# A change to a kernel

A Trainium2 kernel in Tile for eight cores. Each change is traced through the code before it is run; then its result is given, and at the end why.

## The inputs

From the reference program:

~~~python
kernel_name = 'mk_macaron_d2_jaxref_r8_038523'
~~~

The reference program's inputs, by name, type and shape, before any split over the cores:

~~~text
L0_attn_x: bfloat16 [16, 512, 128]
L0_attn_qkv_w: bfloat16 [128, 128]
L0_attn_temp: bfloat16 [16, 1]
L0_attn_out_w: bfloat16 [128, 128]
L0_attn_out_b: bfloat16 [128]
L0_ffn_W1: bfloat16 [4, 128, 512]
L0_ffn_b1: bfloat16 [4, 512]
L0_ffn_W2: bfloat16 [4, 512, 128]
L0_ffn_b2: bfloat16 [4, 128]
L0_ffn_Wg: bfloat16 [128, 4]
L0_ffn_bg: bfloat16 [4]
L1_attn_w_qkv: bfloat16 [128, 384]
L1_attn_w_proj: bfloat16 [128, 128]
L1_attn_b_proj: bfloat16 [128]
L1_ffn_expert_sel: bfloat16 [32, 128]
L1_ffn_keys: bfloat16 [32, 128, 64]
L1_ffn_values: bfloat16 [32, 64, 128]
~~~

## The kernel

This version passes the check below.

~~~python
import ml_dtypes
import numpy as np
from concourse import mybir
F32 = mybir.dt.float32
BF = mybir.dt.bfloat16
OP = mybir.AluOpType
ACT = mybir.ActivationFunctionType
AX = mybir.AxisListType
N = 512
T = 4
NB = 2
H = 16
HD = 8
def input_shard_spec():
    return {"L0_attn_x": (("core_a", "core_b", "hbm"), None, None)}
def _consts():
    c = np.arange(128)
    d = c % HD
    theta = 1.0 / 10000.0 ** (np.arange(0, HD, 2, dtype=np.float32) / HD) * 3.0
    ang = np.arange(N, dtype=np.float32)[None, :] * theta[d // 2][:, None].astype(np.float32)
    cos, sin = np.cos(ang), np.sin(ang)
    ident = np.eye(128)
    mean = np.full((128, 128), 1.0 / 128)
    ones = np.ones((128, 128))
    sel = (c[:, None] // HD == np.arange(H)[None, :]).astype(np.float32)
    km = ((c[:, None] // HD) % 4 == np.arange(4)[None, :]).astype(np.float32)
    return np.concatenate([ident, mean, ones, sel, km, cos, sin], axis=1).astype(ml_dtypes.bfloat16)
def kernel(tc, ins, outs):
    nc = tc.nc
    V, S, G, P = nc.vector, nc.scalar, nc.gpsimd, nc.tensor
    out = outs[0]
    ins = {k: v[tuple(slice(None) for _ in v.shape)] for k, v in ins.items()}
    carr = _consts()
    cdram = nc.inline_tensor(carr, name="mk_consts")
    from contextlib import ExitStack
    with ExitStack() as es:
        pool = lambda name, bufs, **k: es.enter_context(tc.tile_pool(name=name, bufs=bufs, **k))
        import concourse.bass as bass
        W = pool("w", 1)
        X = pool("x", 1)
        wk = pool("wk", 2)
        wk3 = pool("wk3", 3)
        big = pool("big", 2)
        hp = pool("hp", 6)
        pp = pool("pp", 3)
        dr = pool("dr", 2, space=bass.MemoryType.DRAM)
        psS = pool("psS", 2, space=bass.MemoryType.PSUM)
        psY = pool("psY", 2, space=bass.MemoryType.PSUM)
        psH = pool("psH", 2, space=bass.MemoryType.PSUM)
        xv = ins["L0_attn_x"]
        xb = []
        for b in range(NB):
            t = X.tile([128, T, 128], BF, name=f"xin{b}")
            nc.sync.dma_start(out=t[:], in_=xv[b].rearrange("(t p) d -> p t d", p=128))
            xb.append(t)
        cst = W.tile([128, carr.shape[1]], BF, name="cst")
        nc.scalar.dma_start(out=cst[:], in_=cdram[:, :])
        ident, cmean, ones = cst[:, 0:128], cst[:, 128:256], cst[:, 256:384]
        selm, km = cst[:, 384:400], cst[:, 400:404]
        cosT, sinT = cst[:, 404:916], cst[:, 916:1428]
        wg = W.tile([128, 4], BF, name="wg")
        nc.sync.dma_start(out=wg[:], in_=ins["L0_ffn_Wg"][:, :])
        bg = W.tile([128, 4], BF, name="bg")
        nc.sync.dma_start(out=bg[:], in_=ins["L0_ffn_bg"].partition_broadcast(128))
        w1 = W.tile([128, 4, 512], BF, name="w1")
        nc.sync.dma_start(out=w1[:], in_=ins["L0_ffn_W1"].rearrange("e d f -> d e f"))
        b1b = W.tile([128, 16], BF, name="b1b")
        nc.scalar.dma_start(out=b1b[:], in_=ins["L0_ffn_b1"].rearrange("e (c p) -> p (e c)", p=128))
        b1 = W.tile([128, 16], F32, name="b1")
        V.tensor_copy(b1[:], b1b[:])
        w2 = W.tile([128, 16, 128], BF, name="w2")
        nc.sync.dma_start(out=w2[:], in_=ins["L0_ffn_W2"].rearrange("e (c p) d -> p (e c) d", p=128))
        b2 = W.tile([128, 4, 128], BF, name="b2")
        nc.scalar.dma_start(out=b2[:], in_=ins["L0_ffn_b2"].partition_broadcast(128))
        qkvo = W.tile([128, 2, 128], BF, name="qkvo")
        nc.scalar.dma_start(out=qkvo[:, 0, :], in_=ins["L0_attn_qkv_w"][:, :])
        nc.scalar.dma_start(out=qkvo[:, 1, :], in_=ins["L0_attn_out_w"][:, :])
        obb = W.tile([128, 2, 128], BF, name="obb")
        nc.scalar.dma_start(out=obb[:, 0, :], in_=ins["L0_attn_out_b"].partition_broadcast(128))
        nc.scalar.dma_start(out=obb[:, 1, :], in_=ins["L1_attn_b_proj"].partition_broadcast(128))
        temp = W.tile([128, 16], BF, name="temp")
        nc.scalar.dma_start(out=temp[:], in_=ins["L0_attn_temp"].rearrange("h o -> (h o)").partition_broadcast(128))
        esel = W.tile([32, 128], BF, name="esel")
        nc.scalar.dma_start(out=esel[:], in_=ins["L1_ffn_expert_sel"][:, :])
        keys = W.tile([128, 16, 2, 64], BF, name="keys")
        for h in range(2):
            nc.sync.dma_start(
                out=keys[:, :, h, :],
                in_=ins["L1_ffn_keys"][16 * h : 16 * h + 16].rearrange("c d f -> d c f"),
            )
        vals = W.tile([128, 16, 128], BF, name="vals")
        for h in range(2):
            nc.sync.dma_start(
                out=vals[64 * h : 64 * h + 64, :, :],
                in_=ins["L1_ffn_values"][16 * h : 16 * h + 16].rearrange("c f d -> f c d"),
            )
        wqkv = W.tile([128, 3, 128], BF, name="wqkv")
        nc.scalar.dma_start(out=wqkv[:], in_=ins["L1_attn_w_qkv"].rearrange("c (s o) -> c s o", s=3))
        wproj = W.tile([128, 128], BF, name="wproj")
        nc.scalar.dma_start(out=wproj[:], in_=ins["L1_attn_w_proj"][:, :])
        mhalf = W.tile([128, T], F32, name="mhalf")
        G.memset(mhalf[:], -0.5)
        zeros = W.tile([128, 512], BF, name="zeros")
        G.memset(zeros[:], 0.0)
        vaug = []
        for b in range(NB):
            t = X.tile([128, T, H, 32], BF, name=f"vaug{b}")
            G.memset(t[:], 0.0)
            G.memset(t[:, :, :, 8:9], 1.0)
            vaug.append(t)
        wqr = W.tile([128, 2, 128], BF, name="wqr")
        for s in range(2):
            src = wqkv[:, s, :].rearrange("c (i two) -> c i two", two=2)
            dst = wqr[:, s, :].rearrange("c (i two) -> c i two", two=2)
            G.tensor_scalar(dst[:, :, 0:1], src[:, :, 1:2], -1.0, None, OP.mult)
            G.tensor_copy(dst[:, :, 1:2], src[:, :, 0:1])
        wT = W.tile([128, 2, 128], BF, name="wT")
        tp = psH.tile([128, 2, 128], BF, name="h")
        for i in range(2):
            P.transpose(tp[:, i, :], qkvo[:, i, :], ident)
        V.tensor_copy(wT[:], tp[:])
        eselT = W.tile([128, 32], BF, name="eselT")
        tp = psH.tile([128, 32], BF, name="h")
        P.transpose(tp[:], esel[:], ident[0:32, 0:32])
        V.tensor_copy(eselT[:], tp[:])
        selt0 = W.tile([128, 16], F32, name="selt0")
        V.tensor_tensor(selt0[:], selm, temp[:], OP.mult)
        xcur = list(xb)
        xf = [X.tile([128, T, 128], F32, name=f"xf{b}") for b in range(NB)]
        def layernorm(b):
            x = xcur[b]
            st = wk.tile([128, T, 6], F32, name=f"st{b}")
            mv = wk.tile([128, T, 2], F32, name=f"mv{b}")
            for t in range(T):
                V.bn_stats(st[:, t, :], x[:, t, :])
                V.bn_aggr(mv[:, t, :], st[:, t, :])
            ve = wk.tile([128, T], F32, name=f"ve{b}")
            G.tensor_scalar(ve[:], mv[:, :, 1], 1e-5, None, OP.add)
            rs = wk.tile([128, T], F32, name=f"rs{b}")
            G.tensor_tensor(rs[:], ve[:], mhalf[:], OP.pow)
            xn = wk.tile([128, T, 128], BF, name=f"xn{b}")
            for t in range(T):
                V.tensor_scalar(xn[:, t, :], x[:, t, :], mv[:, t, 0:1], rs[:, t : t + 1], OP.subtract, OP.mult)
            tp = psH.tile([128, T, 128], BF, name="h")
            for t in range(T):
                P.transpose(tp[:, t, :], xn[:, t, :], ident)
            xnT = wk.tile([128, T, 128], BF, name=f"xnT{b}")
            V.tensor_copy(xnT[:], tp[:])
            return xnT
        def ffn0(b):
            xnT = layernorm(b)
            lg = psH.tile([128, T, 4], F32, name="h")
            for t in range(T):
                P.matmul(lg[:, t, :], xnT[:, t, :], wg[:], start=True, stop=True)
            lgs = wk.tile([128, T, 4], F32, name=f"lgs{b}")
            V.tensor_tensor(lgs[:], lg[:], bg[:].unsqueeze(1).broadcast_to([128, T, 4]), OP.add)
            mx = wk.tile([128, T], F32, name=f"mx{b}")
            V.tensor_reduce(mx[:], lgs[:], AX.X, OP.max)
            oh = wk.tile([128, T, 4], F32, name=f"oh{b}")
            V.tensor_tensor(oh[:], lgs[:], mx[:].unsqueeze(2).broadcast_to([128, T, 4]), OP.is_ge)
            V.tensor_scalar(oh[:], oh[:], 0.5, None, OP.mult)
            x = xcur[b]
            xo = xf[b]
            for e in range(4):
                hs = []
                for c in range(4):
                    hps = psS.tile([128, 512], F32, name="s")
                    P.matmul(hps[:], w1[:, e, c * 128 : (c + 1) * 128], xnT[:], start=True, stop=True)
                    hT = hp.tile([128, 512], BF, name="hT")
                    S.activation(hT[:], hps[:], ACT.Gelu, bias=b1[:, e * 4 + c : e * 4 + c + 1])
                    hs.append(hT)
                y = psY.tile([128, T, 128], F32, name="y")
                P.matmul(y[:], cmean, b2[:, e, :].unsqueeze(1).broadcast_to([128, T, 128]), start=True, stop=False,
                         skip_group_check=True)
                for c in range(4):
                    for t in range(T):
                        P.matmul(y[:, t, :], hs[c][:, t * 128 : (t + 1) * 128], w2[:, e * 4 + c, :],
                                 start=False, stop=(c == 3), skip_group_check=True)
                src = x if e == 0 else xo
                for t in range(T):
                    V.scalar_tensor_tensor(xo[:, t, :], y[:, t, :], oh[:, t, e : e + 1], src[:, t, :], OP.mult, OP.add)
            xcur[b] = xo
        def attn0(b):
            xnT = layernorm(b)
            x = xcur[b]
            G.tensor_tensor(x[:], x[:], obb[:, 0, :].unsqueeze(1).broadcast_to([128, T, 128]), OP.add)
            wTp = psS.tile([128, 512], F32, name="s")
            P.matmul(wTp[:], wT[:, 0, :], xnT[:], start=True, stop=True)
            wtk = psY.tile([128, T, 128], F32, name="y")
            for t in range(T):
                P.matmul(wtk[:, t, :], xnT[:, t, :], wT[:, 0, :], start=True, stop=True)
            w2T = wk.tile([128, T, 128], BF, name="w2T")
            nrm = wk.tile([128, 1], F32, name="nrm")
            S.activation(w2T[:], wTp[:], ACT.Square, accum_out=nrm[:])
            w2k = wk.tile([128, T, 128], BF, name="w2k")
            S.activation(w2k[:], wtk[:], ACT.Square)
            inv = wk.tile([128, 1], F32, name="inv")
            V.tensor_scalar(inv[:], nrm[:], 1e-24, None, OP.max)
            V.reciprocal(inv[:], inv[:])
            selt = wk.tile([128, 16], BF, name="selt")
            V.tensor_scalar(selt[:], selt0[:], inv[:], None, OP.mult)
            sp = psH.tile([128, T, 16], F32, name="h")
            for t in range(T):
                P.matmul(sp[:, t, :], w2T[:, t, :], selt[:], start=True, stop=True)
            smx = wk.tile([128, T], F32, name="smx")
            V.tensor_reduce(smx[:], sp[:], AX.X, OP.max)
            sd = wk.tile([128, T, 16], F32, name="sd")
            V.tensor_tensor(sd[:], sp[:], smx[:].unsqueeze(2).broadcast_to([128, T, 16]), OP.subtract)
            th = wk.tile([128, T, 16], F32, name="th")
            S.activation(th[:], sd[:], ACT.Tanh, scale=0.5)
            nu = wk.tile([128, T, 16], F32, name="nu")
            V.tensor_scalar(nu[:], th[:], 1.0, None, OP.add)
            de = wk.tile([128, T, 16], F32, name="de")
            V.tensor_scalar(de[:], th[:], -1.0, 1.0, OP.mult, OP.add)
            V.reciprocal(de[:], de[:])
            V.tensor_tensor(nu[:], nu[:], de[:], OP.mult)
            sm = wk.tile([128, T], F32, name="sm")
            V.tensor_reduce(sm[:], nu[:], AX.X, OP.add)
            V.reciprocal(sm[:], sm[:])
            pi = wk.tile([128, T, 16], BF, name="pi")
            V.tensor_tensor(pi[:], nu[:], sm[:].unsqueeze(2).broadcast_to([128, T, 16]), OP.mult)
            dp = psH.tile([128, 2, 16], F32, name="h")
            for i in range(2):
                for t in range(T):
                    P.matmul(dp[:, i, :], w2k[:, t, :] if i == 0 else ones, pi[:, t, :], start=(t == 0), stop=(t == T - 1))
            dsel = wk.tile([128, 2], F32, name="dsel")
            junk = wk.tile([128, 2, 16], F32, name="junk")
            for i in range(2):
                V.scalar_tensor_tensor(junk[:, i, :], dp[:, i, :], 1.0, selm, OP.mult, OP.mult, accum_out=dsel[:, i : i + 1])
            att = wk.tile([128, 2], F32, name="att")
            V.tensor_scalar(att[:, 0:1], dsel[:, 1:2], 1e-8, None, OP.add)
            V.tensor_tensor(att[:, 1:2], att[:, 0:1], dsel[:, 0:1], OP.add)
            V.reciprocal(att[:, 1:2], att[:, 1:2])
            V.scalar_tensor_tensor(att[:, 0:1], att[:, 0:1], -1.0, att[:, 1:2], OP.mult, OP.mult)
            wo = wk.tile([128, 128], BF, name="wo")
            V.tensor_scalar(wo[:], wT[:, 1, :], att[:, 0:1], None, OP.mult)
            ot = wk.tile([128, T, 128], BF, name="ot")
            V.tensor_tensor(
                ot[:].rearrange("p t (h d) -> p (t h) d", d=HD),
                wtk[:].rearrange("p t (h d) -> p (t h) d", d=HD),
                pi[:].rearrange("p t h -> p (t h)").unsqueeze(2).broadcast_to([128, T * 16, HD]),
                OP.mult,
            )
            tp = psH.tile([128, T, 128], BF, name="h")
            for t in range(T):
                P.transpose(tp[:, t, :], ot[:, t, :], ident)
            oT = wk.tile([128, T, 128], BF, name="oT")
            V.tensor_copy(oT[:], tp[:])
            y = psY.tile([128, T, 128], F32, name="y")
            for t in range(T):
                P.matmul(y[:, t, :], oT[:, t, :], wo[:], start=True, stop=True)
            V.tensor_tensor(x[:], y[:], x[:], OP.add)
        def ffn1(b, xo=None):
            xnT = layernorm(b)
            x = xcur[b]
            lg = psH.tile([128, T, 32], F32, name="h")
            for t in range(T):
                P.matmul(lg[:, t, :], xnT[:, t, :], eselT[:], start=True, stop=True)
            lgs = wk.tile([128, T, 32], F32, name="lg1")
            V.tensor_copy(lgs[:], lg[:])
            th = wk.tile([128, T, 32], F32, name="th1")
            S.activation(th[:], lg[:], ACT.Tanh, scale=0.5)
            m8 = wk.tile([128, T, 8], F32, name="m8")
            for t in range(T):
                V.max(m8[:, t, :], lgs[:, t, :])
            V.tensor_scalar(th[:], th[:], 1.0, 0.25, OP.add, OP.mult)
            V.tensor_tensor(lgs[:], lgs[:], m8[:, :, 3:4].broadcast_to([128, T, 32]), OP.is_ge)
            g = wk.tile([128, T, 32], BF, name="g")
            V.tensor_tensor(g[:], th[:], lgs[:], OP.mult)
            gp = psH.tile([32, T, 128], BF, name="h")
            for t in range(T):
                P.transpose(gp[:, t, :], g[:, t, :], ident)
            gT = wk.tile([32, 512], BF, name="gT")
            V.tensor_copy(gT[:], gp[:])
            gd = dr.tile([32, 512], BF, name="gd")
            nc.sync.dma_start(out=gd[:], in_=gT[:])
            gbc = big.tile([128, 16, 512], BF, name="gbc")
            for q in range(4):
                for h in range(2):
                    nc.sync.dma_start(
                        out=gbc[64 * h : 64 * h + 64, 4 * q : 4 * q + 4, :],
                        in_=gd[16 * h + 4 * q : 16 * h + 4 * q + 4, :].partition_broadcast(64),
                    )
            y = psY.tile([128, T, 128], F32, name="y")
            P.matmul(y[:], cmean, zeros[:], start=True, stop=False, skip_group_check=True)
            for c in range(16):
                hps = psH.tile([128, 512], F32, name="h")
                P.matmul(hps[:], keys[:, c, :, :], xnT[:], start=True, stop=True)
                hg = hp.tile([128, 512], BF, name="hT")
                V.scalar_tensor_tensor(hg[:], hps[:], 0.0, gbc[:, c, :], OP.max, OP.mult)
                for t in range(T):
                    P.matmul(y[:, t, :], hg[:, t * 128 : (t + 1) * 128], vals[:, c, :],
                             start=False, stop=(c == 15), skip_group_check=True)
            V.tensor_tensor((x if xo is None else xo)[:], y[:], x[:], OP.add)
        def attn1(b):
            xnT = layernorm(b)
            x = xcur[b]
            G.tensor_tensor(x[:], x[:], obb[:, 1, :].unsqueeze(1).broadcast_to([128, T, 128]), OP.add)
            rot = []
            for s in range(2):
                qp = psH.tile([128, 512], F32, name="h")
                P.matmul(qp[:], wqkv[:, s, :], xnT[:], start=True, stop=True)
                t1 = wk.tile([128, 512], BF, name="rt1")
                V.tensor_tensor(t1[:], qp[:], cosT, OP.mult)
                qp = psH.tile([128, 512], F32, name="h")
                P.matmul(qp[:], wqr[:, s, :], xnT[:], start=True, stop=True)
                t2 = wk.tile([128, 512], BF, name="rt2")
                V.tensor_tensor(t2[:], qp[:], sinT, OP.mult)
                r = wk.tile([128, 512], BF, name=f"rot{s}")
                V.tensor_tensor(r[:], t1[:], t2[:], OP.add)
                rot.append(r)
            k4 = wk.tile([128, 4, 512], BF, name="k4")
            for m in range(4):
                V.tensor_scalar(k4[:, m, :], rot[1][:], km[:, m : m + 1], None, OP.mult)
            vp = psH.tile([128, T, 128], F32, name="h")
            for t in range(T):
                P.matmul(vp[:, t, :], xnT[:, t, :], wqkv[:, 2, :], start=True, stop=True)
            va = vaug[b]
            for t in range(T):
                V.tensor_copy(va[:, t, :, 0:8], vp[:, t, :].rearrange("p (h d) -> p h d", d=HD))
            osb = wk.tile([128, 4, 512], BF, name="osb")
            for m in range(4):
                o = psY.tile([128, 512], F32, name="y")
                for kt in range(T):
                    ps = []
                    for jj in range(2):
                        s = psS.tile([128, 2, 512], F32, name="s")
                        for j2 in range(2):
                            j = 2 * jj + j2
                            P.matmul(s[:, j2, :], k4[32 * j : 32 * j + 32, m, kt * 128 : (kt + 1) * 128],
                                     rot[0][32 * j : 32 * j + 32, :], start=True, stop=True)
                        pe = pp.tile([128, 2, 512], BF, name="pe")
                        S.activation(pe[:], s[:], ACT.Exp, scale=float(HD) ** -0.5)
                        ps.append(pe)
                    for j in range(4):
                        P.matmul(o[32 * j : 32 * j + 32, :], va[:, kt, 4 * j + m, :], ps[j // 2][:, j % 2, :],
                                 start=(kt == 0), stop=(kt == T - 1))
                V.tensor_copy(osb[:, m, :], o[:])
            on = wk.tile([128, T, 128], BF, name="on")
            for t in range(T):
                tp = psH.tile([128, 4, 4, 32], BF, name="h")
                for m in range(4):
                    P.transpose(tp[:, m, :, :], osb[:, m, t * 128 : (t + 1) * 128], ident)
                rc = wk.tile([128, 4, 4], F32, name="rc")
                V.reciprocal(rc[:], tp[:, :, :, 8])
                V.tensor_tensor(
                    on[:, t, :].rearrange("p (j m d) -> p m j d", m=4, d=HD),
                    tp[:, :, :, 0:8],
                    rc[:].unsqueeze(3).broadcast_to([128, 4, 4, HD]),
                    OP.mult,
                )
            tp = psH.tile([128, T, 128], BF, name="h")
            for t in range(T):
                P.transpose(tp[:, t, :], on[:, t, :], ident)
            oT = wk.tile([128, T, 128], BF, name="oT")
            V.tensor_copy(oT[:], tp[:])
            y = psY.tile([128, T, 128], F32, name="y")
            for t in range(T):
                P.matmul(y[:, t, :], oT[:, t, :], wproj[:], start=True, stop=True)
            V.tensor_tensor(x[:], y[:], x[:], OP.add)
        mine = X.tile([128, NB, T, 128], BF, name="mine")
        every = X.tile([128, 8, NB * T * 128], BF, name="every")
        for b in range(NB):
            ffn0(b)
        for b in range(NB):
            attn0(b)
        for b in range(NB):
            ffn0(b)
        ffn1(0)
        attn1(0)
        ffn1(1)
        attn1(1)
        ffn1(0, mine[:, 0, :, :])
        ffn1(1, mine[:, 1, :, :])
        with tc.collective(replica_groups=[list(range(8))], shared_outs=[every[:]], sems=1) as cc:
            (recv,) = cc.sems
            inc = cc.remote_dma_broadcast_einops(
                every[:], mine[:].rearrange("p b t d -> p (b t d)"), remote_sem=recv, repeat="R p f -> S p R f"
            )
            cc.wait_inc(recv, inc, acquire=[every[:]])
        for r in range(8):
            nc.sync.dma_start(
                out=out[2 * r : 2 * r + 2].rearrange("b (t p) d -> p (b t) d", p=128),
                in_=every[:, r, :].rearrange("p (k d) -> p k d", d=128),
            )
~~~

## The check

Each version is built for the chip and then run in the instruction-level simulator with its race detector on. The run must end, and the outputs must be finite and agree with the reference within bounds. A version can fail by a data race, a semaphore race, a deadlock, NaN or inf, wrong values, a read of memory that it has not written, or a refusal by the build. The simulator fills memory that was never written with NaN and refuses most reads of bytes that still belong to an earlier tile. Tile gives a tile its slot at its first write; tiles of one tag take their slots in the order in which the code first writes them, while other ready work may be reordered; a deadlock over slots is found when the kernel is built.

## Change 1, to the kernel above

~~~diff
--- before.py
+++ after.py
@@ -11,6 +11,8 @@
 NB = 2
 H = 16
 HD = 8
+OFFSET = 8.0
+CK = 404
 def input_shard_spec():
     return {"L0_attn_x": (("core_a", "core_b", "hbm"), None, None)}
 def _consts():
@@ -40,48 +42,49 @@
         X = pool("x", 1)
         wk = pool("wk", 2)
         wk3 = pool("wk3", 3)
-        big = pool("big", 2)
-        hp = pool("hp", 6)
-        pp = pool("pp", 3)
+        big = pool("big", 3)
+        hp = pool("hp", 4)
+        pp = pool("pp", 6)
         dr = pool("dr", 2, space=bass.MemoryType.DRAM)
         psS = pool("psS", 2, space=bass.MemoryType.PSUM)
         psY = pool("psY", 2, space=bass.MemoryType.PSUM)
         psH = pool("psH", 2, space=bass.MemoryType.PSUM)
         xv = ins["L0_attn_x"]
-        xb = []
-        for b in range(NB):
-            t = X.tile([128, T, 128], BF, name=f"xin{b}")
-            nc.sync.dma_start(out=t[:], in_=xv[b].rearrange("(t p) d -> p t d", p=128))
-            xb.append(t)
-        cst = W.tile([128, carr.shape[1]], BF, name="cst")
-        nc.scalar.dma_start(out=cst[:], in_=cdram[:, :])
+        xb = [X.tile([128, T, 128], BF, name=f"xin{b}") for b in range(NB)]
+        def ldx(b):
+            nc.sync.dma_start(out=xb[b][:], in_=xv[b].rearrange("(t p) d -> p t d", p=128))
+        ldx(0)
+        cst = W.tile([128, CK], BF, name="cst")
+        nc.scalar.dma_start(out=cst[:], in_=cdram[:, 0:CK])
         ident, cmean, ones = cst[:, 0:128], cst[:, 128:256], cst[:, 256:384]
         selm, km = cst[:, 384:400], cst[:, 400:404]
-        cosT, sinT = cst[:, 404:916], cst[:, 916:1428]
         wg = W.tile([128, 4], BF, name="wg")
-        nc.sync.dma_start(out=wg[:], in_=ins["L0_ffn_Wg"][:, :])
+        nc.sync.dma_start(out=wg[:], in_=ins["L0_ffn_Wg"])
+        w1 = W.tile([128, 4, 512], BF, name="w1")
+        w1v = ins["L0_ffn_W1"].rearrange("e d f -> d e f")
+        nc.sync.dma_start(out=w1[:, 0:1, :], in_=w1v[:, 0:1, :])
+        b1r = W.tile([16, 128], BF, name="b1r")
+        nc.scalar.dma_start(out=b1r[:], in_=ins["L0_ffn_b1"].rearrange("e (c p) -> (e c) p", p=128))
         bg = W.tile([128, 4], BF, name="bg")
-        nc.sync.dma_start(out=bg[:], in_=ins["L0_ffn_bg"].partition_broadcast(128))
-        w1 = W.tile([128, 4, 512], BF, name="w1")
-        nc.sync.dma_start(out=w1[:], in_=ins["L0_ffn_W1"].rearrange("e d f -> d e f"))
-        b1b = W.tile([128, 16], BF, name="b1b")
-        nc.scalar.dma_start(out=b1b[:], in_=ins["L0_ffn_b1"].rearrange("e (c p) -> p (e c)", p=128))
-        b1 = W.tile([128, 16], F32, name="b1")
-        V.tensor_copy(b1[:], b1b[:])
+        nc.scalar.dma_start(out=bg[:], in_=ins["L0_ffn_bg"].partition_broadcast(128))
+        ldx(1)
+        nc.sync.dma_start(out=w1[:, 1:4, :], in_=w1v[:, 1:4, :])
         w2 = W.tile([128, 16, 128], BF, name="w2")
-        nc.sync.dma_start(out=w2[:], in_=ins["L0_ffn_W2"].rearrange("e (c p) d -> p (e c) d", p=128))
+        w2v = ins["L0_ffn_W2"].rearrange("e (c p) d -> p (e c) d", p=128)
+        nc.sync.dma_start(out=w2[:, 0:8, :], in_=w2v[:, 0:8, :])
         b2 = W.tile([128, 4, 128], BF, name="b2")
         nc.scalar.dma_start(out=b2[:], in_=ins["L0_ffn_b2"].partition_broadcast(128))
+        nc.sync.dma_start(out=w2[:, 8:16, :], in_=w2v[:, 8:16, :])
         qkvo = W.tile([128, 2, 128], BF, name="qkvo")
-        nc.scalar.dma_start(out=qkvo[:, 0, :], in_=ins["L0_attn_qkv_w"][:, :])
-        nc.scalar.dma_start(out=qkvo[:, 1, :], in_=ins["L0_attn_out_w"][:, :])
+        nc.sync.dma_start(out=qkvo[:, 0, :], in_=ins["L0_attn_qkv_w"])
+        nc.sync.dma_start(out=qkvo[:, 1, :], in_=ins["L0_attn_out_w"])
         obb = W.tile([128, 2, 128], BF, name="obb")
-        nc.scalar.dma_start(out=obb[:, 0, :], in_=ins["L0_attn_out_b"].partition_broadcast(128))
-        nc.scalar.dma_start(out=obb[:, 1, :], in_=ins["L1_attn_b_proj"].partition_broadcast(128))
+        nc.sync.dma_start(out=obb[:, 0, :], in_=ins["L0_attn_out_b"].partition_broadcast(128))
+        nc.sync.dma_start(out=obb[:, 1, :], in_=ins["L1_attn_b_proj"].partition_broadcast(128))
         temp = W.tile([128, 16], BF, name="temp")
-        nc.scalar.dma_start(out=temp[:], in_=ins["L0_attn_temp"].rearrange("h o -> (h o)").partition_broadcast(128))
+        nc.sync.dma_start(out=temp[:], in_=ins["L0_attn_temp"].rearrange("h o -> (h o)").partition_broadcast(128))
         esel = W.tile([32, 128], BF, name="esel")
-        nc.scalar.dma_start(out=esel[:], in_=ins["L1_ffn_expert_sel"][:, :])
+        nc.sync.dma_start(out=esel[:], in_=ins["L1_ffn_expert_sel"])
         keys = W.tile([128, 16, 2, 64], BF, name="keys")
         for h in range(2):
             nc.sync.dma_start(
@@ -95,93 +98,122 @@
                 in_=ins["L1_ffn_values"][16 * h : 16 * h + 16].rearrange("c f d -> f c d"),
             )
         wqkv = W.tile([128, 3, 128], BF, name="wqkv")
-        nc.scalar.dma_start(out=wqkv[:], in_=ins["L1_attn_w_qkv"].rearrange("c (s o) -> c s o", s=3))
+        nc.sync.dma_start(out=wqkv[:], in_=ins["L1_attn_w_qkv"].rearrange("c (s o) -> c s o", s=3))
         wproj = W.tile([128, 128], BF, name="wproj")
-        nc.scalar.dma_start(out=wproj[:], in_=ins["L1_attn_w_proj"][:, :])
+        nc.sync.dma_start(out=wproj[:], in_=ins["L1_attn_w_proj"])
+        cs = W.tile([128, 2, N], BF, name="cs")
+        nc.sync.dma_start(out=cs[:], in_=cdram[:, CK:].rearrange("p (s n) -> p s n", s=2))
         mhalf = W.tile([128, T], F32, name="mhalf")
         G.memset(mhalf[:], -0.5)
+        warm = W.tile([128, T], F32, name="warm")
+        G.tensor_tensor(warm[:], mhalf[:], mhalf[:], OP.mult)
+        G.tensor_tensor(warm[:], warm[:], mhalf[:], OP.pow)
         zeros = W.tile([128, 512], BF, name="zeros")
         G.memset(zeros[:], 0.0)
-        vaug = []
-        for b in range(NB):
-            t = X.tile([128, T, H, 32], BF, name=f"vaug{b}")
-            G.memset(t[:], 0.0)
-            G.memset(t[:, :, :, 8:9], 1.0)
-            vaug.append(t)
+        vaug = [X.tile([128, T, H, 32], BF, name=f"vaug{b}") for b in range(NB)]
         wqr = W.tile([128, 2, 128], BF, name="wqr")
-        for s in range(2):
-            src = wqkv[:, s, :].rearrange("c (i two) -> c i two", two=2)
-            dst = wqr[:, s, :].rearrange("c (i two) -> c i two", two=2)
-            G.tensor_scalar(dst[:, :, 0:1], src[:, :, 1:2], -1.0, None, OP.mult)
-            G.tensor_copy(dst[:, :, 1:2], src[:, :, 0:1])
         wT = W.tile([128, 2, 128], BF, name="wT")
-        tp = psH.tile([128, 2, 128], BF, name="h")
-        for i in range(2):
-            P.transpose(tp[:, i, :], qkvo[:, i, :], ident)
-        V.tensor_copy(wT[:], tp[:])
         eselT = W.tile([128, 32], BF, name="eselT")
-        tp = psH.tile([128, 32], BF, name="h")
-        P.transpose(tp[:], esel[:], ident[0:32, 0:32])
-        V.tensor_copy(eselT[:], tp[:])
         selt0 = W.tile([128, 16], F32, name="selt0")
-        V.tensor_tensor(selt0[:], selm, temp[:], OP.mult)
+        b1 = W.tile([128, 16], F32, name="b1")
+        tp = psH.tile([128, 16], BF, name="h")
+        P.transpose(tp[:], b1r[:], ident[0:16, 0:16])
+        V.tensor_copy(b1[:], tp[:])
+        def setup_a0():
+            tp = psH.tile([128, 2, 128], BF, name="h")
+            for i in range(2):
+                P.transpose(tp[:, i, :], qkvo[:, i, :], ident)
+            V.tensor_copy(wT[:], tp[:])
+            V.tensor_tensor(selt0[:], selm, temp[:], OP.mult)
+        def setup_f1():
+            for t in vaug:
+                G.memset(t[:], 0.0)
+                G.memset(t[:, :, :, 8:9], 1.0)
+            tp = psH.tile([128, 32], BF, name="h")
+            P.transpose(tp[:], esel[:], ident[0:32, 0:32])
+            V.tensor_copy(eselT[:], tp[:])
+            for s in range(2):
+                src = wqkv[:, s, :].rearrange("c (i two) -> c i two", two=2)
+                dst = wqr[:, s, :].rearrange("c (i two) -> c i two", two=2)
+                G.tensor_scalar(dst[:, :, 0:1], src[:, :, 1:2], -1.0, None, OP.mult)
+                G.tensor_copy(dst[:, :, 1:2], src[:, :, 0:1])
         xcur = list(xb)
         xf = [X.tile([128, T, 128], F32, name=f"xf{b}") for b in range(NB)]
-        def layernorm(b):
-            x = xcur[b]
-            st = wk.tile([128, T, 6], F32, name=f"st{b}")
-            mv = wk.tile([128, T, 2], F32, name=f"mv{b}")
-            for t in range(T):
-                V.bn_stats(st[:, t, :], x[:, t, :])
+        def layernorm(b, t0=0, nt=T):
+            x = xcur[b]
+            st = wk.tile([128, nt, 6], F32, name=f"st{nt}")
+            mv = wk.tile([128, nt, 2], F32, name=f"mv{nt}")
+            for t in range(nt):
+                V.bn_stats(st[:, t, :], x[:, t0 + t, :])
                 V.bn_aggr(mv[:, t, :], st[:, t, :])
-            ve = wk.tile([128, T], F32, name=f"ve{b}")
+            yield "V", 0.3 * nt, 0.2
+            ve = wk.tile([128, nt], F32, name=f"ve{nt}")
             G.tensor_scalar(ve[:], mv[:, :, 1], 1e-5, None, OP.add)
-            rs = wk.tile([128, T], F32, name=f"rs{b}")
-            G.tensor_tensor(rs[:], ve[:], mhalf[:], OP.pow)
-            xn = wk.tile([128, T, 128], BF, name=f"xn{b}")
-            for t in range(T):
-                V.tensor_scalar(xn[:, t, :], x[:, t, :], mv[:, t, 0:1], rs[:, t : t + 1], OP.subtract, OP.mult)
-            tp = psH.tile([128, T, 128], BF, name="h")
-            for t in range(T):
+            rs = wk.tile([128, nt], F32, name=f"rs{nt}")
+            G.tensor_tensor(rs[:], ve[:], mhalf[:, 0:nt], OP.pow)
+            yield "G", 0.3 + 0.25 * nt, 0.3
+            xn = wk.tile([128, nt, 128], BF, name=f"xn{nt}")
+            for t in range(nt):
+                V.tensor_scalar(xn[:, t, :], x[:, t0 + t, :], mv[:, t, 0:1], rs[:, t : t + 1], OP.subtract, OP.mult)
+            yield "V", 0.22 * nt, 0.2
+            tp = psH.tile([128, nt, 128], BF, name="h")
+            for t in range(nt):
                 P.transpose(tp[:, t, :], xn[:, t, :], ident)
-            xnT = wk.tile([128, T, 128], BF, name=f"xnT{b}")
+            xnT = wk3.tile([128, nt, 128], BF, name=f"xnT{nt}")
             V.tensor_copy(xnT[:], tp[:])
+            yield "V", 0.2 + 0.07 * nt, 0.6
             return xnT
         def ffn0(b):
-            xnT = layernorm(b)
+            xnT = yield from layernorm(b)
+            x = xcur[b]
+            xo = xf[b]
+            hq = []
+            def up(p):
+                hps = psS.tile([128, 2, 512], F32, name="s")
+                hT = hp.tile([128, 2, 512], BF, name="hT")
+                for i in range(2):
+                    c = 2 * p + i
+                    P.matmul(hps[:, i, :], w1[:, c // 4, (c % 4) * 128 : (c % 4) * 128 + 128], xnT[:], start=True, stop=True)
+                for i in range(2):
+                    c = 2 * p + i
+                    S.activation(hT[:, i, :], hps[:, i, :], ACT.Gelu, bias=b1[:, c : c + 1])
+                hq.append(hT)
+            up(0)
             lg = psH.tile([128, T, 4], F32, name="h")
             for t in range(T):
                 P.matmul(lg[:, t, :], xnT[:, t, :], wg[:], start=True, stop=True)
-            lgs = wk.tile([128, T, 4], F32, name=f"lgs{b}")
+            lgs = wk.tile([128, T, 4], F32, name="lgs")
             V.tensor_tensor(lgs[:], lg[:], bg[:].unsqueeze(1).broadcast_to([128, T, 4]), OP.add)
-            mx = wk.tile([128, T], F32, name=f"mx{b}")
+            mx = wk.tile([128, T], F32, name="mx")
             V.tensor_reduce(mx[:], lgs[:], AX.X, OP.max)
-            oh = wk.tile([128, T, 4], F32, name=f"oh{b}")
+            oh = wk.tile([128, T, 4], F32, name="oh")
             V.tensor_tensor(oh[:], lgs[:], mx[:].unsqueeze(2).broadcast_to([128, T, 4]), OP.is_ge)
             V.tensor_scalar(oh[:], oh[:], 0.5, None, OP.mult)
-            x = xcur[b]
-            xo = xf[b]
+            yield "S", 1.15, 0.3
+            up(1)
+            yield "S", 1.15, 0.3
             for e in range(4):
-                hs = []
-                for c in range(4):
-                    hps = psS.tile([128, 512], F32, name="s")
-                    P.matmul(hps[:], w1[:, e, c * 128 : (c + 1) * 128], xnT[:], start=True, stop=True)
-                    hT = hp.tile([128, 512], BF, name="hT")
-                    S.activation(hT[:], hps[:], ACT.Gelu, bias=b1[:, e * 4 + c : e * 4 + c + 1])
-                    hs.append(hT)
                 y = psY.tile([128, T, 128], F32, name="y")
                 P.matmul(y[:], cmean, b2[:, e, :].unsqueeze(1).broadcast_to([128, T, 128]), start=True, stop=False,
                          skip_group_check=True)
-                for c in range(4):
-                    for t in range(T):
-                        P.matmul(y[:, t, :], hs[c][:, t * 128 : (t + 1) * 128], w2[:, e * 4 + c, :],
-                                 start=False, stop=(c == 3), skip_group_check=True)
+                for half in range(2):
+                    p = 2 * e + half
+                    if p + 2 < 8:
+                        up(p + 2)
+                    hT = hq[p]
+                    for i in range(2):
+                        c = 2 * half + i
+                        for t in range(T):
+                            P.matmul(y[:, t, :], hT[:, i, t * 128 : (t + 1) * 128], w2[:, e * 4 + c, :],
+                                     start=False, stop=(c == 3), skip_group_check=True)
+                    yield "S", 1.15, 0
                 src = x if e == 0 else xo
                 for t in range(T):
                     V.scalar_tensor_tensor(xo[:, t, :], y[:, t, :], oh[:, t, e : e + 1], src[:, t, :], OP.mult, OP.add)
+                yield "V", 1.0, 0
             xcur[b] = xo
         def attn0(b):
-            xnT = layernorm(b)
+            xnT = yield from layernorm(b)
             x = xcur[b]
             G.tensor_tensor(x[:], x[:], obb[:, 0, :].unsqueeze(1).broadcast_to([128, T, 128]), OP.add)
             wTp = psS.tile([128, 512], F32, name="s")
@@ -199,6 +231,7 @@
             V.reciprocal(inv[:], inv[:])
             selt = wk.tile([128, 16], BF, name="selt")
             V.tensor_scalar(selt[:], selt0[:], inv[:], None, OP.mult)
+            yield "S", 1.2, 0.8
             sp = psH.tile([128, T, 16], F32, name="h")
             for t in range(T):
                 P.matmul(sp[:, t, :], w2T[:, t, :], selt[:], start=True, stop=True)
@@ -219,6 +252,7 @@
             V.reciprocal(sm[:], sm[:])
             pi = wk.tile([128, T, 16], BF, name="pi")
             V.tensor_tensor(pi[:], nu[:], sm[:].unsqueeze(2).broadcast_to([128, T, 16]), OP.mult)
+            yield "V", 2.5, 1.5
             dp = psH.tile([128, 2, 16], F32, name="h")
             for i in range(2):
                 for t in range(T):
@@ -234,6 +268,7 @@
             V.scalar_tensor_tensor(att[:, 0:1], att[:, 0:1], -1.0, att[:, 1:2], OP.mult, OP.mult)
             wo = wk.tile([128, 128], BF, name="wo")
             V.tensor_scalar(wo[:], wT[:, 1, :], att[:, 0:1], None, OP.mult)
+            yield "V", 0.6, 0.5
             ot = wk.tile([128, T, 128], BF, name="ot")
             V.tensor_tensor(
                 ot[:].rearrange("p t (h d) -> p (t h) d", d=HD),
@@ -246,98 +281,131 @@
                 P.transpose(tp[:, t, :], ot[:, t, :], ident)
             oT = wk.tile([128, T, 128], BF, name="oT")
             V.tensor_copy(oT[:], tp[:])
+            yield "V", 1.2, 1.0
             y = psY.tile([128, T, 128], F32, name="y")
             for t in range(T):
                 P.matmul(y[:, t, :], oT[:, t, :], wo[:], start=True, stop=True)
             V.tensor_tensor(x[:], y[:], x[:], OP.add)
-        def ffn1(b, xo=None):
-            xnT = layernorm(b)
-            x = xcur[b]
-            lg = psH.tile([128, T, 32], F32, name="h")
-            for t in range(T):
+            yield "V", 0.6, 0.6
+        def ffn1(b, hf, final):
+            t0 = 2 * hf
+            xnT = yield from layernorm(b, t0, 2)
+            x = xcur[b]
+            lg = psH.tile([128, 2, 32], F32, name="h")
+            for t in range(2):
                 P.matmul(lg[:, t, :], xnT[:, t, :], eselT[:], start=True, stop=True)
-            lgs = wk.tile([128, T, 32], F32, name="lg1")
+            lgs = wk.tile([128, 2, 32], F32, name="lg1")
             V.tensor_copy(lgs[:], lg[:])
-            th = wk.tile([128, T, 32], F32, name="th1")
+            th = wk.tile([128, 2, 32], F32, name="th1")
             S.activation(th[:], lg[:], ACT.Tanh, scale=0.5)
-            m8 = wk.tile([128, T, 8], F32, name="m8")
-            for t in range(T):
+            m8 = wk.tile([128, 2, 8], F32, name="m8")
+            for t in range(2):
                 V.max(m8[:, t, :], lgs[:, t, :])
             V.tensor_scalar(th[:], th[:], 1.0, 0.25, OP.add, OP.mult)
-            V.tensor_tensor(lgs[:], lgs[:], m8[:, :, 3:4].broadcast_to([128, T, 32]), OP.is_ge)
-            g = wk.tile([128, T, 32], BF, name="g")
+            V.tensor_tensor(lgs[:], lgs[:], m8[:, :, 3:4].broadcast_to([128, 2, 32]), OP.is_ge)
+            g = wk.tile([128, 2, 32], BF, name="g")
             V.tensor_tensor(g[:], th[:], lgs[:], OP.mult)
-            gp = psH.tile([32, T, 128], BF, name="h")
-            for t in range(T):
+            yield "V", 0.7, 0.9
+            gp = psH.tile([32, 2, 128], BF, name="h")
+            for t in range(2):
                 P.transpose(gp[:, t, :], g[:, t, :], ident)
-            gT = wk.tile([32, 512], BF, name="gT")
+            gT = wk.tile([32, 256], BF, name="gT")
             V.tensor_copy(gT[:], gp[:])
-            gd = dr.tile([32, 512], BF, name="gd")
+            gd = dr.tile([32, 256], BF, name="gd")
             nc.sync.dma_start(out=gd[:], in_=gT[:])
-            gbc = big.tile([128, 16, 512], BF, name="gbc")
-            for q in range(4):
+            gbc = big.tile([128, 16, 256], BF, name="gbc")
+            for q in range(2):
                 for h in range(2):
                     nc.sync.dma_start(
-                        out=gbc[64 * h : 64 * h + 64, 4 * q : 4 * q + 4, :],
-                        in_=gd[16 * h + 4 * q : 16 * h + 4 * q + 4, :].partition_broadcast(64),
+                        out=gbc[64 * h : 64 * h + 64, 8 * q : 8 * q + 8, :],
+                        in_=gd[16 * h + 8 * q : 16 * h + 8 * q + 8, :].partition_broadcast(64),
                     )
-            y = psY.tile([128, T, 128], F32, name="y")
-            P.matmul(y[:], cmean, zeros[:], start=True, stop=False, skip_group_check=True)
-            for c in range(16):
-                hps = psH.tile([128, 512], F32, name="h")
-                P.matmul(hps[:], keys[:, c, :, :], xnT[:], start=True, stop=True)
-                hg = hp.tile([128, 512], BF, name="hT")
-                V.scalar_tensor_tensor(hg[:], hps[:], 0.0, gbc[:, c, :], OP.max, OP.mult)
-                for t in range(T):
-                    P.matmul(y[:, t, :], hg[:, t * 128 : (t + 1) * 128], vals[:, c, :],
-                             start=False, stop=(c == 15), skip_group_check=True)
-            V.tensor_tensor((x if xo is None else xo)[:], y[:], x[:], OP.add)
-        def attn1(b):
-            xnT = layernorm(b)
-            x = xcur[b]
-            G.tensor_tensor(x[:], x[:], obb[:, 1, :].unsqueeze(1).broadcast_to([128, T, 128]), OP.add)
-            rot = []
-            for s in range(2):
-                qp = psH.tile([128, 512], F32, name="h")
-                P.matmul(qp[:], wqkv[:, s, :], xnT[:], start=True, stop=True)
-                t1 = wk.tile([128, 512], BF, name="rt1")
-                V.tensor_tensor(t1[:], qp[:], cosT, OP.mult)
-                qp = psH.tile([128, 512], F32, name="h")
-                P.matmul(qp[:], wqr[:, s, :], xnT[:], start=True, stop=True)
-                t2 = wk.tile([128, 512], BF, name="rt2")
-                V.tensor_tensor(t2[:], qp[:], sinT, OP.mult)
-                r = wk.tile([128, 512], BF, name=f"rot{s}")
-                V.tensor_tensor(r[:], t1[:], t2[:], OP.add)
-                rot.append(r)
-            k4 = wk.tile([128, 4, 512], BF, name="k4")
+            yield "V", 0.2, 6.0
+            y = psY.tile([128, 2, 128], F32, name="y")
+            P.matmul(y[:], cmean, zeros[:, 0:256], start=True, stop=False, skip_group_check=True)
+            for p in range(8):
+                hps = psH.tile([128, 2, 256], F32, name="h")
+                for i in range(2):
+                    P.matmul(hps[:, i, :], keys[:, 2 * p + i, :, :], xnT[:], start=True, stop=True)
+                hg = hp.tile([128, 2, 256], BF, name="hg")
+                V.scalar_tensor_tensor(hg[:], hps[:], 0.0, gbc[:, 2 * p : 2 * p + 2, :], OP.max, OP.mult)
+                for i in range(2):
+                    for t in range(2):
+                        P.matmul(y[:, t, :], hg[:, i, t * 128 : (t + 1) * 128], vals[:, 2 * p + i, :],
+                                 start=False, stop=(p == 7 and i == 1), skip_group_check=True)
+                yield "V", 0.62, 0
+            dst = mine[:, b, t0 : t0 + 2, :] if final else x[:, t0 : t0 + 2, :]
+            V.tensor_tensor(dst, y[:], x[:, t0 : t0 + 2, :], OP.add)
+            yield "V", 0.35, 0.5
+        qT = [X.tile([128, N], BF, name=f"qT{b}") for b in range(NB)]
+        k4 = [X.tile([128, 4, N], BF, name=f"k4{b}") for b in range(NB)]
+        def qkv1(b, hf):
+            t0 = 2 * hf
+            sl = slice(256 * hf, 256 * hf + 256)
+            xnT = yield from layernorm(b, t0, 2)
+            x = xcur[b]
+            G.tensor_tensor(x[:, t0 : t0 + 2, :], x[:, t0 : t0 + 2, :],
+                            obb[:, 1, :].unsqueeze(1).broadcast_to([128, 2, 128]), OP.add)
+            tt = []
+            for i, w in enumerate((wqkv, wqr)):
+                qp = psH.tile([128, 2, 256], F32, name="h")
+                for s in range(2):
+                    P.matmul(qp[:, s, :], w[:, s, :], xnT[:], start=True, stop=True)
+                t1 = wk.tile([128, 2, 256], BF, name=f"rt{i}")
+                V.tensor_tensor(t1[:], qp[:], cs[:, i, sl].unsqueeze(1).broadcast_to([128, 2, 256]), OP.mult)
+                tt.append(t1)
+            vp = psH.tile([128, 2, 128], F32, name="h")
+            for t in range(2):
+                P.matmul(vp[:, t, :], xnT[:, t, :], wqkv[:, 2, :], start=True, stop=True)
+            V.tensor_tensor(qT[b][:, sl], tt[0][:, 0, :], tt[1][:, 0, :], OP.add)
+            kr = wk.tile([128, 256], BF, name="kr")
+            V.tensor_tensor(kr[:], tt[0][:, 1, :], tt[1][:, 1, :], OP.add)
             for m in range(4):
-                V.tensor_scalar(k4[:, m, :], rot[1][:], km[:, m : m + 1], None, OP.mult)
-            vp = psH.tile([128, T, 128], F32, name="h")
-            for t in range(T):
-                P.matmul(vp[:, t, :], xnT[:, t, :], wqkv[:, 2, :], start=True, stop=True)
+                V.tensor_scalar(k4[b][:, m, sl], kr[:], km[:, m : m + 1], None, OP.mult)
+            V.tensor_copy(vaug[b][:, t0 : t0 + 2, :, 0:8], vp[:].rearrange("p t (h d) -> p t h d", d=HD))
+            yield "V", 2.8, 1.0
+        def attn1(b, qh):
+            x = xcur[b]
+            t0 = 2 * qh
+            sl = slice(256 * qh, 256 * qh + 256)
             va = vaug[b]
-            for t in range(T):
-                V.tensor_copy(va[:, t, :, 0:8], vp[:, t, :].rearrange("p (h d) -> p h d", d=HD))
-            osb = wk.tile([128, 4, 512], BF, name="osb")
+            osb = wk.tile([128, 4, 256], BF, name="osb")
+            pend = []
+            ot = {}
+            def av():
+                m, kp, pes = pend.pop(0)
+                if kp == 0 and m % 2 == 0:
+                    ot[0] = psY.tile([128, 2, 256], F32, name="y")
+                o = ot[0]
+                for k2 in range(2):
+                    for j in range(4):
+                        kt = 2 * kp + k2
+                        P.matmul(o[32 * j : 32 * j + 32, m % 2, :], va[:, kt, 4 * j + m, :], pes[j // 2][:, j % 2, k2, :],
+                                 start=(kt == 0), stop=(kt == T - 1))
+                if kp == 1 and m % 2 == 1:
+                    V.tensor_copy(osb[:, m - 1 : m + 1, :], o[:])
             for m in range(4):
-                o = psY.tile([128, 512], F32, name="y")
-                for kt in range(T):
-                    ps = []
+                for kp in range(2):
+                    pes = []
                     for jj in range(2):
-                        s = psS.tile([128, 2, 512], F32, name="s")
-                        for j2 in range(2):
-                            j = 2 * jj + j2
-                            P.matmul(s[:, j2, :], k4[32 * j : 32 * j + 32, m, kt * 128 : (kt + 1) * 128],
-                                     rot[0][32 * j : 32 * j + 32, :], start=True, stop=True)
-                        pe = pp.tile([128, 2, 512], BF, name="pe")
+                        s = psS.tile([128, 2, 2, 256], F32, name="s")
+                        for k2 in range(2):
+                            for j2 in range(2):
+                                j = 2 * jj + j2
+                                kt = 2 * kp + k2
+                                P.matmul(s[:, j2, k2, :], k4[b][32 * j : 32 * j + 32, m, kt * 128 : (kt + 1) * 128],
+                                         qT[b][32 * j : 32 * j + 32, sl], start=True, stop=True)
+                        pe = pp.tile([128, 2, 2, 256], BF, name="pe")
                         S.activation(pe[:], s[:], ACT.Exp, scale=float(HD) ** -0.5)
-                        ps.append(pe)
-                    for j in range(4):
-                        P.matmul(o[32 * j : 32 * j + 32, :], va[:, kt, 4 * j + m, :], ps[j // 2][:, j % 2, :],
-                                 start=(kt == 0), stop=(kt == T - 1))
-                V.tensor_copy(osb[:, m, :], o[:])
-            on = wk.tile([128, T, 128], BF, name="on")
-            for t in range(T):
+                        pes.append(pe)
+                        yield "S", 0.92, 0
+                    pend.append((m, kp, pes))
+                    if len(pend) > 1:
+                        av()
+            av()
+            yield "V", 0.6, 1.0
+            on = wk.tile([128, 2, 128], BF, name="on")
+            for t in range(2):
                 tp = psH.tile([128, 4, 4, 32], BF, name="h")
                 for m in range(4):
                     P.transpose(tp[:, m, :, :], osb[:, m, t * 128 : (t + 1) * 128], ident)
@@ -349,29 +417,57 @@
                     rc[:].unsqueeze(3).broadcast_to([128, 4, 4, HD]),
                     OP.mult,
                 )
-            tp = psH.tile([128, T, 128], BF, name="h")
-            for t in range(T):
+            tp = psH.tile([128, 2, 128], BF, name="h")
+            for t in range(2):
                 P.transpose(tp[:, t, :], on[:, t, :], ident)
-            oT = wk.tile([128, T, 128], BF, name="oT")
+            oT = wk.tile([128, 2, 128], BF, name="oT1")
             V.tensor_copy(oT[:], tp[:])
-            y = psY.tile([128, T, 128], F32, name="y")
-            for t in range(T):
+            y = psH.tile([128, 2, 128], F32, name="h")
+            for t in range(2):
                 P.matmul(y[:, t, :], oT[:, t, :], wproj[:], start=True, stop=True)
-            V.tensor_tensor(x[:], y[:], x[:], OP.add)
+            V.tensor_tensor(x[:, t0 : t0 + 2, :], y[:], x[:, t0 : t0 + 2, :], OP.add)
+            yield "V", 1.5, 2.0
         mine = X.tile([128, NB, T, 128], BF, name="mine")
         every = X.tile([128, 8, NB * T * 128], BF, name="every")
+        tasks = {}
+        def task(name, gen, deps, bias=0.0):
+            tasks[name] = [gen, deps, bias]
         for b in range(NB):
-            ffn0(b)
-        for b in range(NB):
-            attn0(b)
-        for b in range(NB):
-            ffn0(b)
-        ffn1(0)
-        attn1(0)
-        ffn1(1)
-        attn1(1)
-        ffn1(0, mine[:, 0, :, :])
-        ffn1(1, mine[:, 1, :, :])
+            off = OFFSET * b
+            task(("f0", b), ffn0(b), [], off)
+            task(("a0", b), attn0(b), [("f0", b)])
+            task(("f0b", b), ffn0(b), [("a0", b)])
+            for hf in range(2):
+                task(("f1", b, hf), ffn1(b, hf, False), [("f0b", b)])
+                task(("qkv", b, hf), qkv1(b, hf), [("f1", b, hf)])
+            for qh in range(2):
+                task(("a1", b, qh), attn1(b, qh), [("qkv", b, 0), ("qkv", b, 1)] + ([("a1", b, 0)] if qh else [("a1", 0, 1)] if b else []))
+                task(("f1b", b, qh), ffn1(b, qh, True), [("a1", b, qh)])
+        done, clock, free = {}, {}, {"V": 0.0, "S": 0.0, "G": 0.0}
+        todo, live = dict(tasks), {}
+        n_setup = 0
+        while todo or live:
+            for k in list(todo):
+                gen, deps, bias = todo[k]
+                if all(d in done for d in deps):
+                    live[k] = gen
+                    clock[k] = max([done[d] for d in deps] + [bias])
+                    del todo[k]
+            k = min(live, key=lambda q: clock[q])
+            if k[0] == "a0" and n_setup == 0:
+                setup_a0()
+                n_setup = 1
+            if k[0] == "f0b" and n_setup == 1:
+                setup_f1()
+                n_setup = 2
+            try:
+                eng, dur, lat = next(live[k])
+                st = max(clock[k], free[eng])
+                free[eng] = st + dur
+                clock[k] = st + dur + lat
+            except StopIteration:
+                done[k] = clock[k]
+                del live[k]
         with tc.collective(replica_groups=[list(range(8))], shared_outs=[every[:]], sems=1) as cc:
             (recv,) = cc.sems
             inc = cc.remote_dma_broadcast_einops(
~~~

### Trace

1. Hunks in order.
- `OFFSET`, `CK`: constants for the emission order and the constant table split.
- Pools: `big` 2→3, `hp` 6→4, `pp` 3→6; `psS`, `psY`, `psH` keep two slots each.
- Loads: `xin` through `ldx`, `cst` cut to 404 columns with `cs` [128,2,512] loaded later; `w1`, `w2` in pieces; bias as `b1r` [16,128].
- Setup: `warm`; `b1` by PE transpose; `setup_a0`, `setup_f1` deferred.
- `layernorm`: generator over `nt` chunks; tags `st{nt}`…; `xnT{nt}` moves to `wk3` (three slots).
- `ffn0`: paired `up`, `hT` and `s` of two halves, one `y` per expert.
- `attn0`: yields only.
- `ffn1`: half-sequence tasks; tags `h`, `hg`, `gbc`, `y`.
- `qkv1`, persistent `qT`, `k4`; `attn1` by query half.
- Driver: list scheduler over generators fixing the code order.

2. PSUM space. `s` of [128,2,512] or [128,2,2,256] F32 is 4096 bytes, two banks, twice: 4. `y` at most 2048 bytes, twice: 2. `h` at most 2048 bytes, twice: 2. Sum 8 of 8 banks, so the space fits.

3. Bias path. `P.transpose(tp[:], b1r[:], ident[0:16, 0:16])` turns [16,128] into [128,16]; row `e*4+c` becomes column `c` of `up`'s running index 0..15. `V.tensor_copy(b1[:], tp[:])` converts to F32 before the first Gelu. Same values as the old `b1b`.

4. Deferred setup: are `wT`, `eselT`, `wqr`, `vaug` written before their readers? `setup_a0()` runs when the first `a0` is picked, before its first `next`. `setup_f1()` runs at the first `f0b`; `f1` and `qkv` depend on `f0b`. Every reader comes later in code.

5. Row tiles in `attn1`. `s[:, j2, k2, :]`: the step of `j2` is 512 F32, one bank, so row tile `32*j` with j2=0 writes bank 0 and j2=1 bank 1. Two k2 writes to one bank share a row tile. The Trainium skill warns only about different row tiles in one bank, and that does not occur.

6. Accumulation in `av`. `o[32*j.., m % 2, :]` puts m=0 and m=1 in one bank. m=0 runs kt 0..3 to its `stop` before m=1's `start` clears the bits; cleared bits leave m=0's data alone, per the skill's PSUM page. The read of `o` comes after m=1 ends. In `ffn1` the bank is opened once with a zero matmul and never restarted. Values hold.

7. Slots across interleaved tasks. `ffn1` holds `xnT2` from its layernorm to its last `P.matmul(hps[:, i, :], keys[...], xnT[:] ...)`. `wk3` gives `xnT2` three slots. How many `ffn1` halves overlap? Four are not final: A=f1(0,0), B=f1(0,1), C=f1(1,0), D=f1(1,1). The driver has no limit by slots; only clocks and deps order them.

8. Clocks for the two chains. A lone `ffn0`: layernorm 1.4, 1.6, 1.08, 1.08, to 5.16; two `up` yields of 1.45 to 8.06; four experts of 1.15+1.15+1.0 to 21.3. Chain 1 starts at 8. While both want S, each is slowed alike, so the gap stays near 8 to 10. `f0(0)` ends near 24, `f0(1)` near 32; `a0` adds 5.2+2.0+4.0+1.1+2.2+1.2, about 15.6; `f0b(0)` ends at T0 near 62, `f0b(1)` at T1 about T0+9.

9. A and B from T0. Layernorm with nt=2: 0.8, 1.1, 0.64, 0.94 per half, with V and G shared, about 4; then 0.7+0.9 each; then `yield "V", 0.2, 6.0`. First chunk near T0+12. Sixteen yields of 0.62 on V take about 10, so A's eighth chunk is emitted near T0+21 or later.

10. C and D from T1. Their `xnT2` copies are emitted around T1+4 to T1+6, so T0+13 to T0+15, followed by their `lg` matmuls. A is then at one of its first few chunks of eight. The margin is several microseconds of the model clock, so an error of two or three in step 8 does not remove the overlap.

11. Slot count for `xnT2` in code order: A slot 0, B slot 1, C slot 2, D needs a release. No `qkv` has run, since it needs its `f1`. A releases only after chunk p=7. So D's `V.tensor_copy(xnT[:], tp[:])` waits for A's last `hps` matmul.

12. Could A simply run ahead, since ready work may be reordered? A's chunks need tiles of tag `h` in `psH`. D's next `h` tile is `lg = psH.tile([128, 2, 32], F32, name="h")`, first written by a matmul reading D's `xnT`. Tiles of one tag are first written in code order. A's chunks p≥4 or so stand after D's `lg` in that order. Thus A's `hps` waits for D's `lg`, D's `lg` waits for D's `xnT2`, and that waits for A's last `hps`. A cycle, and D's unread `tp` holds one of the two `psH` slots as well. B's `xnT2` cannot free a slot either: B alternates with A and its remaining `hps` tiles also come after D's `lg`.

13. Does any line keep D back? Its task has deps `[("f0b", b)]` only, and `bias` is 0. C and D become live together with equal clocks and alternate through `min(live, ...)`. Nothing waits for A.

14. A second instance of the same shape: `gbc` has three slots, so D's `gbc` also waits for A; and `y` has two, held by A and B, so C's `y` waits too. These come later in code than step 12's point.

15. Other overlaps. `f0b(1)` wanting `y` while A and B hold both stalls its `hT` and `s`, which are tags A does not use, but also C and D, whose `h` tiles depend on its result. `a1` starts only after both `qkv` of its batch, and its first `o` follows four exps, so it would mostly meet at most two `y` holders.

16. Weighing: arithmetic, banks and setup order hold. The slot cycle through `xnT2` and `h` follows from the fixed emission order and is independent of run-time schedule; its uncertain part is the hand-run clock, which has several microseconds to spare. The forecast is a slot deadlock found when the kernel is built.

Verdict before the run: it deadlocks (chance of passing: 13 in 100).

### Result

The version deadlocked.

~~~text
concourse.bass_interp.DeadlockException: Deadlock detected!
Tile y_1413 (needed by I-1414, InstMatmult from kernel.py::325) is waiting for a slot of tag 'y' (without tag= or offset=, a tile's tag is its name) of pool 'psY' (bufs=2); all of that tag's slots are held by y_1226, y_1237.
Tile xnT2_1265 (needed by I-1266, InstTensorCopy from kernel.py::163) is waiting for a slot of tag 'xnT2' (without tag= or offset=, a tile's tag is its name) of pool 'wk3' (bufs=3); all of that tag's slots are held by xnT2_1096, xnT2_1101, xnT2_1221.
If the tiles on a line above must be live at the same time, raise bufs= for their tag or give some of them another tag.
Core 0, ins I-1298, InstMatmult from kernel.py::296 deadlocked waiting for instruction I-1266, InstTensorCopy from kernel.py::163 to complete in instruction I-1298
Core 0, ins I-1299, InstMatmult from kernel.py::296 deadlocked waiting for instruction I-1266, InstTensorCopy from kernel.py::163 to complete in instruction I-1299
Core 0, ins I-1299, InstMatmult from kernel.py::296 deadlocked waiting for instruction I-1298, InstMatmult from kernel.py::296 to start in instruction I-1299
Core 0, ins I-1301, InstTensorCopy from kernel.py::298 deadlocked waiting for instruction I-1299, InstMatmult from kernel.py::296 to complete in instruction I-1301
Core 0, ins I-1301, InstTensorCopy from kernel.py::298 deadlocked waiting for instruction I-1298, InstMatmult from kernel.py::296 to complete in instruction I-1301
Core 0, ins I-1303, InstActivation from kernel.py::300 deadlocked waiting for instruction I-1299, InstMatmult from kernel.py::296 to complete in instruction I-1303
Core 0, ins I-1303, InstActivation from kernel.py::300 deadlocked waiting for instruction I-1301, InstTensorCopy from kernel.py::298 to complete in instruction I-1303
Core 0, ins I-1303, InstActivation from kernel.py::300 deadlocked waiting for instruction I-1298, InstMatmult from kernel.py::296 to complete in instruction I-1303
[cut]
~~~

## Trying a fix

Steps 11 and 12 found the fault: `xnT2_1096`, `xnT2_1101` and `xnT2_1221` fill the three slots, `xnT2_1265` waits, and I-1298 and I-1299 wait for its copy I-1266. Step 14 covers `y_1413` behind `y_1226` and `y_1237`. More slots cannot cure `y` in full PSUM; the driver must limit live tasks.

~~~diff
--- before.py
+++ after.py
@@ -450,5 +450,5 @@
             for k in list(todo):
                 gen, deps, bias = todo[k]
-                if all(d in done for d in deps):
+                if len(live) < NB and all(d in done for d in deps):
                     live[k] = gen
                     clock[k] = max([done[d] for d in deps] + [bias])
~~~

Two live tasks hold at most two `y`, two `xnT2` and two `gbc` tiles, within two, three and three slots, and a finished task has emitted all its releases. The batches still interleave. Two `ffn0` tasks briefly want a fifth `hT`, but the oldest needs only its own `y` to be released. Any ready task may be admitted, so the driver cannot stall. The new emission order may expose a numerical fault or race that the deadlock hid. Chance of passing: 86 in 100.

The patched version passed the check.

The passing run confirms that limiting live tasks removes the deadlock over both tags; the patched version was not run on a chip. It cures the fault for the check but adds more order than needed: `qkv1`, which takes no `y`, also counts, and a third ready task's overlap is given up. "the driver must limit live tasks" is too strong: the start of each `ffn1`'s `y` could be gated on an earlier release instead. That alone would leave the `xnT2` wait, whose tile comes before `y` in each task and which would need its own mend, such as a fourth slot.

## Why change 1 failed

Rule (the check and the message): a tile waits for a slot of its tag, and first writes within one tag follow code order. So it is a deadlock when no holder of the tag can be released without the waiting tile. The need may be indirect: here A's release needs `h` tiles that stand in code after D's `lg`, and D's `lg` needs the waiting `xnT2`. A later tile of another tag does no harm where no earlier first write of that tag, and no release of an earlier tile of that tag, depends on the waiter. In the first kernel each `ffn1` call emitted all its chunks before the next began, so its releases stood earlier in code.

On a chip. The build stops while the instructions are being ordered, so no program exists and nothing reaches a chip.

The trace in hindsight. The forecast was right, by the right cause. Steps 11 and 12 decided it.

Step 10 is false for C: "A is then at one of its first few chunks". By the order of the ids in the message, C's `xnT2` came before A's `y`, so C's copy was emitted before A's first chunk. Step 12's "A's chunks p≥4 or so" is likely too high: the spacing of the ids up to D's `lg` fits about two chunks each of A and B. The cycle is the same.

Steps 8 to 10 rested on estimated clocks; the message settles the overlap. It also confirms step 14's `y` wait, while step 14's `gbc` wait is not in the printed message. In the patched version at most two tasks are live, so four halves no longer overlap and neither shortage arises.

To carry over. When generator tasks replace whole calls run in sequence, count how many tasks can hold each tag at once against its `bufs`, and where they can outnumber it, check that some holder can be released without the waiting tile, also through the code order of first writes in the other tags.
